# A change to a kernel

A Trainium2 kernel in raw Bass. Each change is traced through the code before it is run; then its result is given, and at the end why.

## The inputs

From the reference program:

~~~python
kernel_name = 'mk_macaron_d1_jaxref_r4_8f3172'
~~~

The reference program's inputs, by name, type and shape:

~~~text
L0_attn_x: float32 [2, 1024, 512]
L0_attn_w_qkv: float32 [1536, 512]
L0_attn_w_out: float32 [512, 512]
L0_attn_b_out: float32 [512]
L0_ffn_gate_up_proj: float32 [8, 704, 512]
L0_ffn_down_proj: float32 [8, 512, 352]
L0_ffn_router_w: float32 [8, 512]
~~~

## The kernel

This version passes the check below. Parts that the changes do not touch are left out, as marked.

~~~python
from contextlib import ExitStack, contextmanager
import concourse.bass as bass
from concourse import mybir
ALU = mybir.AluOpType
ACT = mybir.ActivationFunctionType
AX = mybir.AxisListType
F32 = mybir.dt.float32
F32R = mybir.dt.float32r
P = 128
BANK = 512
class Count:
    def __init__(self, seq, per_seq, credit=0):
        self.base, self.per_seq, self.n = seq * per_seq + credit, per_seq, 0
    def next(self, k=1):
        self.n += k
        return self.base + self.n
    def now(self):
        return self.base + self.n
    def ago(self, k):
        return self.base + (self.n - k)
@contextmanager
def looped(i, times, per_turn):
    before = [(c, c.base, c.n) for c in per_turn]
    for c, k in per_turn.items():
        c.base = c.base + i * k
    yield
    for c, base, n in before:
        assert c.n - n == per_turn[c], (c.n - n, per_turn[c])
        c.base, c.n = base, n + per_turn[c] * times
def macaron_block(nc, x, w_gu, w_dn, w_router, w_qk, w_v, w_out, b_out, expert_rows, key_blocks, out):
    D = x.shape[1]
    KC = D // P
    SEQS = 2
    TOK = x.shape[0] // SEQS
    TT = TOK // P
    HALVES = TOK // BANK
    TPH = TT // HALVES
    NE = w_router.shape[2]
    PAIRS = w_dn.shape[0]
    TILES = 2 * PAIRS
    HEADS, DH = 16, 32
    HG = P // DH
    GROUPS = HEADS // HG
    STACK = 3 * DH
    SCALE = float(DH) ** -0.5
    EPS = 1e-5
    LOOP_PAIRS = (PAIRS - 3) // 2
    assert TILES * P == expert_rows.shape[1] and PAIRS == 3 + 2 * LOOP_PAIRS and HALVES == 2
    A_UNITS = HG * (TT * HALVES + HALVES)
    MOE_AUX = TT + 1 + HALVES + TILES * HALVES
    FINISH = GROUPS * HALVES * (1 + TT)
    ATT_AUX = GROUPS * (2 * HALVES + A_UNITS + HALVES) + FINISH
    AUX = 2 * MOE_AUX + TT + ATT_AUX
    GU = 2 * TILES * HALVES
    DN = 2 * PAIRS * TT + TT
    ST = GROUPS * HALVES * TT * 2
    STEPS = GROUPS * HALVES * TT
    STEP_LINKS = 3 * (7 + TT) + 2 * 9 + GROUPS * 2 * HALVES + HEADS * 2 + GROUPS * HALVES * 3
    assert AUX % 2 == 0 and DN % 2 == 0
    with ExitStack() as ctx:
        def sb(where, name, shape, dt=F32):
            return where.enter_context(nc.sbuf_tensor(name, shape, dt))
        def sem(name):
            return ctx.enter_context(nc.semaphore(name))
# ... lines 65 to 79 left out
        with ExitStack() as moe:
# ... lines 81 to 86 left out
            gu_raw = sb(moe, "gu_raw", [P, 2, 2 * KC * P])
            gu_hi = sb(moe, "gu_hi", [P, 2, 2 * KC * P], F32R)
            gu_lo = sb(moe, "gu_lo", [P, 2, 2 * KC * P], F32R)
            h_sb = sb(moe, "h_sb", [P, 2, D])
            sb(moe, "unused", [P, 1024])
            act_hi = sb(moe, "act_hi", [P, 4, TOK], F32R)
            act_lo = sb(moe, "act_lo", [P, 4, TOK], F32R)
            sel_all = sb(moe, "sel_all", [2 * NE, TILES, P])
            logits_lo = sb(moe, "logits_lo", [P, TT, NE])
            logits = sb(moe, "logits", [P, TT, NE])
            top = sb(moe, "top", [P, TT, 1])
            shifted = sb(moe, "shifted", [P, TT, NE])
            expd = sb(moe, "expd", [P, TT, NE])
            beats = sb(moe, "beats", [P, NE, TT, NE])
            rank = sb(moe, "rank", [P, TT, NE])
            picked = sb(moe, "picked", [P, TT, NE])
            total = sb(moe, "total", [P, TT, 1])
            inv_total = sb(moe, "inv_total", [P, TT, 1])
            combine = sb(moe, "combine", [P, TT, NE])
            combine_s = sb(moe, "combine_s", [P, TT, 2 * NE], F32R)
            combineT = sb(moe, "combineT", [2 * NE, TOK], F32R)
            sel = sb(moe, "sel", [2 * NE, 2, P], F32R)
        with ExitStack() as att:
            qst, kst = [], []
            for slot in range(2):
                qst.append(sb(att, f"qst{slot}", [P, HG, TOK], F32R))
                kst.append(sb(att, f"kst{slot}", [P, HG, TOK], F32R))
            probsT = sb(att, "probsT", [P, 2, HG, BANK])
            block_out = sb(att, "block_out", [P, TT, BANK])
            v_sb = sb(att, "v_sb", [P, TT, D])
            qkT_hi = sb(att, "qkT_hi", [P, 2, BANK], F32R)
            qkT_lo = sb(att, "qkT_lo", [P, 2, BANK], F32R)
            qk_hi = sb(att, "qk_hi", [P, 2, KC, P], F32R)
            with ExitStack() as under_lo:
                qk_raw = sb(under_lo, "qk_raw", [P, 2, KC, P])
            qk_lo = sb(att, "qk_lo", [P, 2, KC, P], F32R)
            first_out = sb(att, "first_out", [P, HALVES, BANK])
# ... lines 124 to 134 left out
        gu_ps = ctx.enter_context(nc.psum_tensor("gu_ps", [P, 4, BANK], F32))
        aux_ps = ctx.enter_context(nc.psum_tensor("aux_ps", [P, 2, BANK], F32))
        dn_ps = ctx.enter_context(nc.psum_tensor("dn_ps", [P, 2, BANK], F32))
        x_in, x_out, const_in, bias_in = sem("x_in"), sem("x_out"), sem("const_in"), sem("bias_in")
        gu_in = [sem("gu_in0"), sem("gu_in1")]
        dn_in, sel_in, attn_w_in, qk_w_in = sem("dn_in"), sem("sel_in"), sem("attn_w_in"), sem("qk_w_in")
        stack_in = [sem(f"stack_in{k}") for k in range(2 * HALVES)]
        head_in = [sem(f"head_in{h}") for h in range(HG)]
# ... lines 143 to 147 left out
        attn_w_hi, qk_w_hi = sem("attn_w_hi"), sem("qk_w_hi")
# ... lines 149 to 152 left out
        out_copied = sem("out_copied")
# ... lines 154 to 156 left out
        aux_drained = sem("aux_drained")
# ... lines 158 to 160 left out
        attn_w_lo, qk_w_lo = sem("attn_w_lo"), sem("qk_w_lo")
        dn_drained = sem("dn_drained")
        below_ready, max_ready = sem("below_ready"), sem("max_ready")
        sums_drained = sem("sums_drained")
        w_ready, outT_ready = sem("w_ready"), sem("outT_ready")
        aux_full, gate_full, up_full, dn_full = sem("aux_full"), sem("gate_full"), sem("up_full"), sem("dn_full")
        scores_full, out_full, v_full = sem("scores_full"), sem("out_full"), sem("v_full")
        probs_used = sem("probs_used")
        x_rows = x.rearrange("(s t p) d -> s p t d", s=SEQS, p=P)
        out_rows = out.rearrange("(s t p) d -> s p t d", s=SEQS, p=P)
        V_AHEAD = 2
        PROJ = [(0, 0), (1, 0), (0, 1), (1, 1)]
        PROJ_STEP = {(0, 0): TT - 1, (1, 0): TT + TPH - 1, (0, 1): 2 * TT - 1, (1, 1): 2 * TT - 1}
        FIRST_STEP = 3
        def queue_bank(k):
            if MOE_AUX + TT <= k < MOE_AUX + TT + ATT_AUX:
                return gu_ps[:, 2 + k % 4, :] if k % 4 < 2 else aux_ps[:, k % 4 - 2, :]
            return aux_ps[:, k % 2, :]
        A_GAP = 4
        def a_units():
            units = []
            for h in range(HG):
                for k in range(TT * HALVES):
                    if h and k == A_GAP:
                        units += [("row", h - 1, n) for n in range(HALVES)]
                    units.append(("scores", h, k // HALVES, k % HALVES))
            return units + [("row", HG - 1, n) for n in range(HALVES)]
# ... lines 188 to 204 left out
        def last_units():
            half = GROUPS * HALVES - 1
            return [("sum", half)] + [("block", half, j) for j in range(TT)]
        def first_units():
            units = [("v", t) for t in range(TPH)] + [("proj", 0, part, n) for part, n in PROJ]
            units += [("v", t) for t in range(TPH, TPH + V_AHEAD)]
            rest = [("v", t) for t in range(TPH + V_AHEAD, TT)] + [("proj", 1, part, n) for part, n in PROJ]
            maxima = [("A", 0, u) for u in a_units()]
            for k, u in enumerate(rest):
                units += maxima[len(maxima) * k // len(rest):len(maxima) * (k + 1) // len(rest)]
                units.append(u)
            return units
        def all_units():
            order = [u for u in first_units() if u[0] != "v"]
            for st, places in enumerate(attention_steps()):
                for u in sum(places, []):
                    order.append(("A", st // (HALVES * TT) + 1, u) if u[0] in ("scores", "row") else u)
            return order + last_units()
        NUMBER = {u: k for k, u in enumerate(all_units())}
        assert len(NUMBER) == ATT_AUX
        UNIT_DMAS = 16 * 3 * HG
        STACKED = GROUPS - 1
        HEAD_DMAS = 16 * 3 * 2 * HALVES
        block = ctx.enter_context(nc.Block())
        @block.sync
        def _(sp):
            sp.sem_inc(x_out, 16)
            sp.dma_start(router_raw[:], w_router).then_inc(const_in, 16)
            sp.dma_start(key_rows[STACK:STACK + 2 * TT, :], key_blocks).then_inc(const_in, 16)
            with sp.Fori(0, SEQS) as seq:
                hi_c, lo_c = Count(seq, 2 * TILES), Count(seq, 2 * TILES)
                dhi_c, dlo_c = Count(seq, 2 * PAIRS), Count(seq, 2 * PAIRS)
                drained_c = Count(seq, AUX, 2)
                scores_c = Count(seq, ST)
                dn_c = Count(seq, DN, 2)
                def load_moe():
                    sp.dma_start(sel_all[:].rearrange("e j r -> e (j r)"), expert_rows).then_inc(sel_in, 16)
                    with sp.Fori(0, PAIRS) as i:
                        with looped(i, PAIRS, {hi_c: 2, lo_c: 2, dhi_c: 1, dlo_c: 1}):
                            for s in range(2):
                                sp.wait_ge(gu_hi_done, hi_c.next())
                                sp.wait_ge(gu_lo_done, lo_c.next())
                                sp.dma_start(gu_raw[:, s, :], w_gu[i * 2 + s]).then_inc(gu_in[s], 16)
                            sp.wait_ge(dn_hi_done, dhi_c.next())
                            sp.wait_ge(dn_lo_done, dlo_c.next())
                            sp.dma_start(dn_raw[:].rearrange("p a d -> p (a d)"), w_dn[i]).then_inc(dn_in, 16)
                sp.wait_ge(x_out, seq * 16 + 16)
                sp.dma_start(x_sb[:], x_rows[seq]).then_inc(x_in, 16)
                load_moe()
                sp.wait_ge(gu_hi_done, hi_c.now() + 2)
                sp.wait_ge(gu_lo_done, lo_c.now() + 2)
                sp.dma_start(gu_raw[:].rearrange("p a d -> p (a d)"), w_v).then_inc(attn_w_in, 16)
                before_units = drained_c.next(MOE_AUX + TT)
                for g in range(GROUPS):
                    if g == 0:
                        sp.wait_ge(aux_drained, before_units)
                        sp.dma_start(first_out[:, 0, :], b_out.partition_broadcast(P)).then_inc(bias_in, 16)
                    else:
                        sp.wait_ge(aux_drained, before_units + (NUMBER[("proj", g - 1) + PROJ[-1]] + 1))
                    sp.dma_start(qk_raw[:].rearrange("p a c f -> p (a c f)"), w_qk[g]).then_inc(qk_w_in, 16)
                    if g == 1:
                        for h in range(HG):
                            for k, (part, n) in enumerate(PROJ):
                                for r in range(3):
                                    sp.dma_start((kst if part else qst)[0][r * DH:(r + 1) * DH, h, n * BANK:(n + 1) * BANK].bitcast(F32),
                                                 block_out[h * DH:(h + 1) * DH, 2 * k + (r == 2 - part), :]).then_inc(head_in[h], 16)
                    for k, (part, n) in enumerate(PROJ if g else []):
                        sp.wait_ge(aux_drained, before_units + (NUMBER[("proj", g, part, n)] + 1))
                        for r in range(3):
                            src = qkT_lo if r == 2 - part else qkT_hi
                            for h in range(HG):
                                sp.dma_start((kst if part else qst)[g % 2][r * DH:(r + 1) * DH, h, n * BANK:(n + 1) * BANK].bitcast(F32),
                                             src[h * DH:(h + 1) * DH, k % 2, :].bitcast(F32)).then_inc(stack_in[k], 16)
                scores_c.next(ST)
                sp.wait_ge(scores_full, scores_c.now())
                sp.dma_start(gu_raw[:].rearrange("p a d -> p (a d)"), w_out).then_inc(attn_w_in, 16)
                dn_c.next(PAIRS * TT + TT)
                sp.wait_ge(dn_drained, dn_c.now())
                load_moe()
                dn_c.next(PAIRS * TT)
                sp.wait_ge(dn_drained, dn_c.now())
                sp.dma_start(out_rows[seq], x_sb[:]).then_inc(x_out, 16)
            sp.wait_ge(x_out, 16 * (SEQS + 1))
        @block.gpsimd
        def _(pool):
            nc.gpsimd.memset(ident[:], 0.0).then_inc(ident_zero, 1)
            nc.gpsimd.memset(one_col[:], 0.0).then_inc(ident_zero, 1)
            pool.wait_ge(ident_zero, 2)
            nc.gpsimd.memset(one_col[:, DH - 1:DH], 1.0).then_inc(consts_done, 1)
            nc.gpsimd.affine_select(out=ident[:], in_=ident[:], compare_op=ALU.not_equal, fill=1.0, base=0,
                                    pattern=[[-1, P]], channel_multiplier=1).then_inc(consts_done, 1)
            with pool.Fori(0, SEQS) as seq:
                drained_c = Count(seq, AUX, 2)
                drained_c.next(MOE_AUX + TT)
                pool.wait_ge(bias_in, seq * 16 + 16)
                pool.wait_ge(aux_drained, drained_c.now())
                for t in range(TT):
                    nc.gpsimd.tensor_tensor(x_sb[:, t, :], x_sb[:, t, :], first_out[:, 0, :], ALU.add).then_inc(bias_added, 1)
                first = drained_c.now()
                for half in range(GROUPS * HALVES):
                    for j in range(1, TT):
                        pool.wait_ge(aux_drained, first + (NUMBER[("block", half, j)] + 1))
                        if half or j > 1:
                            pool.wait_ge(terms_added, seq * (GROUPS * HALVES * (TT - 1)) + (half * (TT - 1) + j - 1))
                        nc.gpsimd.tensor_tensor(acc[:], acc[:], term[:, j % 2, :], ALU.add).then_inc(terms_added, 1)
        @block.scalar
        def _(act):
# ... lines 312 to 318 left out
            with act.Fori(0, SEQS) as seq:
# ... lines 320 to 330 left out
                def layer_norm():
                    act.wait_ge(var_ready, var_c.next())
                    nc.scalar.activation(ln[:, 1, :], ln[:, 0, :], ACT.Sqrt).then_inc(std_ready, 1)
                    act.wait_ge(ln_ready, ln_c.next())
                    for t in range(TT):
                        if t >= 2:
                            act.wait_ge(aux_full, full_c.next())
                        nc.scalar.activation(h_sb[:, t % 2, :], x_sb[:, t, :], ACT.Identity,
                                             scale=ln[:, 4, t:t + 1], bias=ln[:, 5, t:t + 1]).then_inc(h_ready, 1)
                    full_c.next(2)
                def split_gu(s, j):
                    act.wait_ge(gu_in[s], gin_c[s].next() * 16)
                    nc.scalar.activation(sel[:, s, :], sel_all[:, bass.ds(j, 1), :], ACT.Copy)
                    nc.scalar.activation(gu_hi[:, s, :], gu_raw[:, s, :], ACT.Copy).then_inc(gu_hi_done, 1)
# ... lines 345 to 359 left out
                def moe(split_v):
                    act.wait_ge(sel_in, sel_c.next() * 16)
                    split_gu(0, 0)
                    split_gu(1, 1)
                    layer_norm()
                    act.wait_ge(shifted_ready, shifted_c.next())
                    nc.scalar.activation(expd[:], shifted[:], ACT.Exp).then_inc(exp_ready, 1)
                    pair(0, True, first=True)
                    pair(1, True, first=True)
                    per = {gin_c[0]: 2, gin_c[1]: 2, din_c: 2, gate_c: 4 * HALVES, up_c: 4 * HALVES,
                           freed_c: 4 * HALVES, dn_c: 2 * TT}
                    with act.Fori(0, LOOP_PAIRS) as i:
                        with looped(i, LOOP_PAIRS, per):
                            for k in range(2):
                                dn_c.next(TT)
                                pair(i * 2 + 2 + k, True, s0=2 * k)
                    dn_c.next(TT)
                    pair(PAIRS - 1, False)
                    act.wait_ge(up_full, up_c.now())
                    if split_v:
                        act.wait_ge(attn_w_in, seq * 32 + 16)
                        nc.scalar.activation(gu_hi[:], gu_raw[:], ACT.Copy).then_inc(attn_w_hi, 1)
                    dn_c.next(2 * TT)
# ... lines 383 to 386 left out
                def ones_for_max(slot):
                    for h in range(HG):
                        nc.scalar.activation(kst[slot][STACK:STACK + 2 * TT, h, :].rearrange("r (j k) -> r j k", k=P),
                                             key_rows[STACK:STACK + 2 * TT, :].unsqueeze(2).to_broadcast([2 * TT, TT, P]),
                                             ACT.Copy).then_inc(ones_in_stack, 1)
                def split_qk(g):
                    act.wait_ge(qk_w_in, qin_c.next() * 16)
                    nc.scalar.activation(qk_hi[:], qk_raw[:], ACT.Copy).then_inc(qk_w_hi, 1)
                split_qk(0)
                act.wait_ge(aux_drained, drained_c.now())
                ones_for_max(0)
                nc.scalar.activation(beta[:].rearrange("p t h d -> p (t h d)"), hT_hi[:].rearrange("p c t -> p (c t)")[:, 0:TT * P],
                                     ACT.Copy, scale=0.0).then_inc(beta_zero, 1)
                act.wait_ge(beta_zero, seq + 1)
                def blocks_beta(h):
                    act.wait_ge(below_ready, below_c.next())
                    nc.scalar.activation(beta[:, :, h, 0:TT], below_max[:], ACT.Exp, scale=SCALE).then_inc(beta_ready, 1)
                def copy_block(step):
                    half, j = divmod(step, TT)
                    act.wait_ge(out_full, out_c.next())
                    if half:
                        act.wait_ge(aux_drained, drained_c.base + (drained_c.n + NUMBER[("block", half - 1, j)] + 1))
                    nc.scalar.activation(block_out[:, j, :], dn_ps[:, 0, :], ACT.Copy).then_inc(out_copied, 1)
                for u in first_units():
                    if u[0] == "v":
                        act.wait_ge(v_full, seq * TT + (u[1] + 1))
                        nc.scalar.activation(v_sb[:, u[1], :], gu_ps[:, u[1] % 2, :], ACT.Copy).then_inc(v_drained, 1)
                    if u == ("v", TT - 1):
                        ones_for_max(1)
# ... lines 416 to 419 left out
                for step, places in enumerate(attention_steps()):
                    if step < STEPS:
                        for pr in range(2):
                            act.wait_ge(scores_full, scores_c.next())
                            if pr == 0:
                                act.wait_ge(probs_used, used_c.next())
                            nc.scalar.activation(probsT[:, step % 2, 2 * pr:2 * pr + 2, :],
                                                 gu_ps[:, 0:2, :], ACT.Exp, scale=SCALE).then_inc(probs_ready, 1)
# ... lines 428 to 431 left out
                    for u in sum(places, []):
                        if u[0] == "row" and u[2] == 0:
                            blocks_beta(u[1])
                    g = step // (HALVES * TT)
                    if step == g * HALVES * TT and g + 2 < GROUPS:
                        split_qk(g + 2)
                act.wait_ge(attn_w_in, seq * 32 + 32)
                nc.scalar.activation(gu_hi[:], gu_raw[:], ACT.Copy).then_inc(attn_w_hi, 1)
                dn_c.next(TT)
                full_c.n = AUX - MOE_AUX
                moe(False)
                assert dn_c.n == DN and gate_c.n == GU and used_c.n == STEPS
        @block.vector
        def _(dve):
# ... lines 446 to 456 left out
            ins.then_inc(router_ready, 1)
            v.tensor_reduce(in_head[:], ident[:].rearrange("p (h d) -> p h d", d=DH), AX.X, ALU.add).then_inc(router_ready, 1)
            dve.wait_ge(router_ready, 2)
            v.tensor_copy(head_rows[:].rearrange("p (h d) -> p h d", d=DH),
                          in_head[:].to_broadcast([P, HG, DH])).then_inc(router_ready, 1)
            dve.wait_ge(const_in, 32)
            v.tensor_copy(router[:, :, 0:NE], router_raw[:]).then_inc(router_ready, 1)
            dve.wait_ge(router_ready, 4)
            v.tensor_tensor(router[:, :, NE:2 * NE], router_raw[:], router[:, :, 0:NE].bitcast(F32),
                            ALU.subtract).then_inc(router_ready, 1)
            with dve.Fori(0, SEQS) as seq:
                step_c = Count(seq, STEP_LINKS)
# ... lines 469 to 475 left out
                def link(ins):
                    ins.then_inc(dve_step, 1)
                    dve.wait_ge(dve_step, step_c.next())
                def aux_unit():
                    bank = queue_bank(full_c.n)
                    dve.wait_ge(aux_full, full_c.next())
                    drained_c.next()
                    return bank
# ... lines 484 to 537 left out
                def split_gu(s):
                    dve.wait_ge(gu_hi_done, ghi_c.next())
                    v.tensor_tensor(gu_lo[:, s, :], gu_raw[:, s, :], gu_hi[:, s, :].bitcast(F32),
                                    ALU.subtract).then_inc(gu_lo_done, 1)
                def evacuate(s0, split_next):
# ... lines 543 to 545 left out
                    for s in range(2):
                        for n in range(HALVES):
# ... lines 548 to 558 left out
                            v.tensor_tensor(act_lo[:, s0 + s, cols], acts[:, n, :],
                                            act_hi[:, s0 + s, cols].bitcast(F32), ALU.subtract).then_inc(act_ready, 1)
                        if split_next:
                            split_gu(s)
                def add_down():
                    for t in range(TT):
                        at = dn_c.n % 2
                        dve.wait_ge(dn_full, dn_c.next())
                        v.scalar_tensor_tensor(out=x_sb[:, t, :], in0=dn_ps[:, at, :], scalar=0.5, in1=x_sb[:, t, :],
                                               op0=ALU.mult, op1=ALU.add).then_inc(dn_drained, 1)
                def moe(split_v):
                    layer_norm()
                    split_gu(0)
                    split_gu(1)
                    route()
                    evacuate(0, True)
                    evacuate(2, True)
                    add_down()
                    per = {full_c: 4 * HALVES, drained_c: 4 * HALVES, silu_c: 4 * HALVES, up_c: 4 * HALVES,
                           acts_c: 4 * HALVES, act_hi_c: 4 * HALVES, ghi_c: 4, dhi_c: 2, dn_c: 2 * TT}
                    with dve.Fori(0, LOOP_PAIRS) as i:
                        with looped(i, LOOP_PAIRS, per):
                            evacuate(0, True)
                            add_down()
                            evacuate(2, True)
                            add_down()
                    evacuate(0, False)
                    add_down()
                    if split_v:
                        dve.wait_ge(attn_w_hi, seq * 2 + 1)
                        v.tensor_tensor(gu_lo[:], gu_raw[:], gu_hi[:].bitcast(F32), ALU.subtract).then_inc(attn_w_lo, 1)
                    add_down()
                    dve.wait_ge(dn_drained, dn_c.now() + 2)
                dve.wait_ge(x_in, seq * 16 + 16)
                moe(True)
                layer_norm()
                def split_qk():
                    dve.wait_ge(qk_w_hi, qhi_c.next())
                    v.tensor_tensor(qk_lo[:], qk_raw[:], qk_hi[:].bitcast(F32), ALU.subtract).then_inc(qk_w_lo, 1)
                split_qk()
                def proj_unit(g, part, n):
                    k = PROJ.index((part, n))
                    if g:
                        hi, lo = qkT_hi[:, k % 2, :], qkT_lo[:, k % 2, :]
                    else:
                        hi, lo = block_out[:, 2 * k, :].bitcast(F32R), block_out[:, 2 * k + 1, :]
                    if g > 1 or g and k >= 2:
                        before, quarter = divmod((g - 1) * 2 * HALVES + k - 2, 2 * HALVES)
                        dve.wait_ge(stack_in[quarter], seq * (STACKED * UNIT_DMAS) + (before + 1) * UNIT_DMAS)
                    ps = aux_unit()
                    link(v.tensor_copy(hi, ps))
                    v.tensor_tensor(lo, ps, hi.bitcast(F32), ALU.subtract).then_inc(aux_drained, 1)
                def a_unit(g, u):
                    if u[0] == "scores":
                        _, h, qt, kh = u
                        ps = aux_unit().rearrange("p (j k) -> p j k", k=P)
                        v.tensor_reduce(block_max[:, qt, kh * TPH:(kh + 1) * TPH], ps, AX.X, ALU.max).then_inc(aux_drained, 1)
                        if (qt, kh) == (TT - 1, HALVES - 1):
                            dve.wait_ge(aux_drained, drained_c.now())
                            v.tensor_scalar(neg_max[:], block_max[:], -1.0, None, ALU.mult)
                            link(v.tensor_reduce(full_max[:], block_max[:], AX.X, ALU.max))
                            if g or h:
                                dve.wait_ge(beta_ready, seq * HEADS + (g * HG + h))
                            v.tensor_tensor(below_max[:], block_max[:], full_max[:].to_broadcast([P, TT, TT]),
                                            ALU.subtract).then_inc(below_ready, 1)
                            link(v.tensor_copy(neg_max_s[:, :, :, 0], neg_max[:]))
                            v.tensor_tensor(neg_max_s[:, :, :, 1], neg_max[:], neg_max_s[:, :, :, 0].bitcast(F32),
                                            ALU.subtract).then_inc(max_ready, 1)
                    else:
                        _, h, n = u
# ... lines 629 to 631 left out
                def weights(half):
                    n = half % HALVES
                    dve.wait_ge(probs_used, seq * STEPS + (2 + (half + 1) * TT))
                    if half:
                        dve.wait_ge(terms_added, seq * (GROUPS * HALVES * (TT - 1)) + (half * (TT - 1) - 1))
                    v.tensor_tensor(term[:, 0, :], dn_ps[:, 1, :], betaT[:, n * BANK:(n + 1) * BANK],
                                    ALU.mult).then_inc(sums_drained, 1)
                    dve.wait_ge(sums_drained, seq * (GROUPS * HALVES) + (half + 2))
                    link(v.tensor_copy(w_hi[:], term[:, 0, :]))
                    v.tensor_tensor(w_lo[:], term[:, 0, :], w_hi[:].bitcast(F32), ALU.subtract).then_inc(w_ready, 1)
                def finish_unit(u):
                    if u[0] == "sum":
                        ps = aux_unit()
                        v.reciprocal(inv_sum[:], ps).then_inc(aux_drained, 1)
                        return
                    _, half, j = u
                    ps = aux_unit()
                    if j >= 3:
                        dve.wait_ge(terms_added, seq * (GROUPS * HALVES * (TT - 1)) + (half * (TT - 1) + j - 2))
                    if j == 0 and half > HALVES:
                        dve.wait_ge(outT_ready, seq * (GROUPS * HALVES) + half)
                    dve.wait_ge(out_copied, seq * STEPS + (half * TT + j + 2))
                    out = term[:, j % 2, :] if j else acc[:]
                    v.tensor_tensor(out, block_out[:, j, :], ps, ALU.mult).then_inc(aux_drained, 1)
                def split_out(src, half):
                    g, n = divmod(half, HALVES)
                    cols = slice(n * BANK, (n + 1) * BANK)
                    link(v.tensor_copy(hT_hi[:, g, cols], src))
                    v.tensor_tensor(hT_lo[:, g, cols], src, hT_hi[:, g, cols].bitcast(F32),
                                    ALU.subtract).then_inc(outT_ready, 1)
                def finish(half):
                    dve.wait_ge(terms_added, seq * (GROUPS * HALVES * (TT - 1)) + (half + 1) * (TT - 1))
                    if half == 0:
                        dve.wait_ge(bias_added, (seq + 1) * TT)
                    if half < HALVES:
                        link(v.tensor_tensor(first_out[:, half, :], acc[:], inv_sum[:], ALU.mult))
                        return
                    if half == HALVES:
                        for k in range(HALVES):
                            split_out(first_out[:, k, :], k)
                    link(v.tensor_tensor(acc[:], acc[:], inv_sum[:], ALU.mult))
                    split_out(acc[:], half)
# ... lines 674 to 678 left out
                    elif u[0] == "A":
                        a_unit(0, u[2])
                for step, places in enumerate(attention_steps()):
                    g = step // (HALVES * TT)
                    if step == g * HALVES * TT + 1 and g + 2 < GROUPS:
                        split_qk()
                    if step % TT == 1 and step > 2 * TT:
                        finish(step // TT - 2)
                    for place in range(3):
                        for u in places[place]:
                            if u[0] in ("scores", "row"):
                                a_unit(g + 1, u)
                            elif u[0] == "proj":
                                proj_unit(*u[1:])
                            elif u[0] == "beta":
                                v.tensor_copy(betaT[:, u[2] * BANK:(u[2] + 1) * BANK], aux_unit()).then_inc(aux_drained, 1)
                            else:
                                finish_unit(u)
                        if place == 1 and step and step % TT == 0:
                            weights(step // TT - 1)
                finish(GROUPS * HALVES - 2)
                for u in last_units():
                    finish_unit(u)
                finish(GROUPS * HALVES - 1)
                dve.wait_ge(attn_w_hi, seq * 2 + 2)
                v.tensor_tensor(gu_lo[:], gu_raw[:], gu_hi[:].bitcast(F32), ALU.subtract).then_inc(attn_w_lo, 1)
                dve.wait_ge(bias_added, (seq + 1) * TT)
                for t in range(TT):
                    at = dn_c.n % 2
                    dve.wait_ge(dn_full, dn_c.next())
                    v.tensor_tensor(x_sb[:, t, :], dn_ps[:, at, :], x_sb[:, t, :], ALU.add).then_inc(dn_drained, 1)
                dve.wait_ge(dn_drained, dn_c.now() + 2)
                moe(False)
                assert step_c.n == STEP_LINKS, step_c.n
                assert full_c.n == AUX and dn_c.n == DN and up_c.n == GU
        @block.tensor
        def _(pe):
            def product(ps, lhs, rhs, last=None):
                parts = [(c, a, b) for a, b in ((0, 0), (0, 1), (1, 0)) for c in range(KC)]
                for n, (c, a, b) in enumerate(parts):
                    mm = pe.matmul(ps, lhs(c, a), rhs(c, b), start=n == 0, stop=n == len(parts) - 1)
                return mm
# ... lines 721 to 723 left out
            with pe.Fori(0, SEQS) as seq:
# ... lines 725 to 735 left out
                def aux_bank():
                    k = aux_c.n
                    aux_c.next()
                    pe.wait_ge(aux_drained, aux_c.ago(2) if MOE_AUX + TT <= k < MOE_AUX + TT + ATT_AUX else aux_c.now())
                    return queue_bank(k)
                def drained(unit):
                    pe.wait_ge(aux_drained, aux_c.base + (unit + 1 + 2))
                def hT(lo, c, cols):
                    return (hT_lo if lo else hT_hi)[:, c, cols]
                def layer_norm():
                    for t in range(TT):
                        pe.wait_ge(h_ready, h_c.next())
                        ps = aux_bank()
                        for c in range(KC):
                            mm = pe.transpose(ps[:, c * P:(c + 1) * P], h_sb[:, t % 2, c * P:(c + 1) * P], ident[:])
                        mm.then_inc(aux_full, 1)
                def unit(s, n, before_combine=None):
                    sl, cols = s % 2, slice(n * BANK, (n + 1) * BANK)
                    def w(part):
                        return lambda c, lo: (gu_lo if lo else gu_hi)[:, sl, (part * KC + c) * P:(part * KC + c + 1) * P]
                    pe.wait_ge(silu_ready, gate_c.next())
                    product(gu_ps[:, n, :], w(0), lambda c, lo: hT(lo, c, cols)).then_inc(gate_full, 1)
                    if before_combine:
                        before_combine()
                    ps = aux_bank()
                    pe.matmul(ps, sel[:, sl, :], combineT[:, cols], start=True, stop=True).then_inc(aux_full, 1)
                    pe.wait_ge(acts_done, up_c.next())
                    product(gu_ps[:, 2 + n, :], w(1), lambda c, lo: hT(lo, c, cols)).then_inc(up_full, 1)
                def gate_up(s0, before_combine=None):
                    for s in range(2):
                        pe.wait_ge(gu_hi_done, ghi_c.next())
                        pe.wait_ge(gu_lo_done, glo_c.next())
                        for n in range(HALVES):
                            unit(s, n, before_combine if (s, n) == (0, 0) else None)
# ... lines 770 to 782 left out
                def moe():
                    first = aux_c.n
                    layer_norm()
                    ps = aux_bank()
                    for t in range(TT):
                        drained(first + t)
                        cols = slice(t * P, (t + 1) * P)
                        lg = ps[:, t * 2 * NE:(t + 1) * 2 * NE]
                        for c in range(KC):
                            pe.matmul(lg, hT_hi[:, c, cols], router[:, c, :], start=c == 0, stop=False)
                        for c in range(KC):
                            mm = pe.matmul(lg[:, 0:NE], hT_lo[:, c, cols], router[:, c, 0:NE], start=False, stop=c == KC - 1)
                    mm.then_inc(aux_full, 1)
                    gate_up(0, before_combine=combine_rows)
                    gate_up(2)
                    down(0)
                    per = {aux_c: 4 * HALVES, gate_c: 4 * HALVES, up_c: 4 * HALVES, ghi_c: 4, glo_c: 4,
                           dhi_c: 2, dlo_c: 2, act_c: 4 * HALVES, dn_c: 2 * TT}
                    with pe.Fori(0, LOOP_PAIRS) as i:
                        with looped(i, LOOP_PAIRS, per):
                            gate_up(0)
                            down(2)
                            gate_up(2)
                            down(0)
                    gate_up(0)
                    down(2)
                    down(0)
                def combine_rows():
                    pe.wait_ge(combine_ready, cw_c.next())
                    for n in range(HALVES):
                        ps = aux_bank()
                        for q in range(TPH):
                            mm = pe.transpose(ps[0:2 * NE, q * P:(q + 1) * P],
                                              combine_s[:, n * TPH + q, :].bitcast(F32), ident[:])
                        mm.then_inc(aux_full, 1)
                    drained(aux_c.n - 1)
# ... lines 819 to 823 left out
                def w512(c, lo):
                    w = (gu_lo if lo else gu_hi)[:].rearrange("p a (b d) -> p (a b) d", d=D)
                    return w[:, c, :]
                pe.wait_ge(silu_ready, gate_c.now() + 2)
                def v_tile(t):
                    pe.wait_ge(v_drained, seq * TT + (t + 1))
                    product(gu_ps[:, t % 2, :], lambda c, lo: hT(lo, c, slice(t * P, (t + 1) * P)), w512).then_inc(v_full, 1)
                def proj_unit(g, part, n):
                    if (part, n) == PROJ[0]:
                        pe.wait_ge(qk_w_hi, qhi_c.next())
                        pe.wait_ge(qk_w_lo, qlo_c.next())
                    ps = aux_bank()
                    product(ps, lambda c, lo: (qk_lo if lo else qk_hi)[:, part, c, :],
                            lambda c, lo: hT(lo, c, slice(n * BANK, (n + 1) * BANK))).then_inc(aux_full, 1)
# ... lines 838 to 857 left out
                def beta_unit(g, n):
                    if n == 0:
                        pe.wait_ge(beta_ready, seq * HEADS + (g + 1) * HG)
                    ps = aux_bank()
                    for c in range(TPH):
                        mm = pe.transpose(ps[:, c * P:(c + 1) * P],
                                          beta[:, n * TPH + c, :, :].rearrange("p h d -> p (h d)"), ident[:])
                    mm.then_inc(aux_full, 1)
                def finish_unit(u):
                    if u[0] == "sum":
                        pe.wait_ge(w_ready, seq * (GROUPS * HALVES) + (u[1] + 1))
                        lhs = head_rows[:]
                    else:
                        lhs = block_rows[:, u[2], :]
                    ps = aux_bank()
                    pe.matmul(ps, lhs, w_hi[:], start=True, stop=False)
                    pe.matmul(ps, lhs, w_lo[:], start=False, stop=True).then_inc(aux_full, 1)
                def probs_v(step):
                    half, kt = divmod(step, TT)
                    g = half // HALVES
                    probs_c.next(2)
                    pe.wait_ge(probs_ready, probs_c.now())
                    pe.wait_ge(out_copied, seq * STEPS + (step + 1))
                    for h in range(HG):
                        mm = pe.matmul(dn_ps[h * DH:(h + 1) * DH, 0, :], v_sb[:, kt, g * P + h * DH:g * P + (h + 1) * DH],
                                       probsT[:, step % 2, h, :], start=True, stop=True, tile_position=(0, h * DH))
                    mm.then_inc(out_full, 1)
                def row_sums(step):
                    half, kt = divmod(step, TT)
                    if kt == 0:
                        pe.wait_ge(sums_drained, seq * (GROUPS * HALVES) + (half + 1))
                    for h in range(HG):
                        mm = pe.matmul(dn_ps[h * DH:(h + 1) * DH, 1, :], one_col[:, DH - 1 - kt:2 * DH - 1 - kt],
                                       probsT[:, step % 2, h, :], start=kt == 0, stop=kt == TT - 1,
                                       tile_position=(0, h * DH))
                    mm.then_inc(probs_used, 1)
                before_units = aux_c.n
                for u in first_units():
# ... lines 896 to 902 left out
                for step, places in enumerate(attention_steps()):
# ... lines 904 to 909 left out
                    for place in range(3):
                        if place < 2 and step < STEPS:
                            pe.wait_ge(probs_ready, scores_c.next())
                            for h in (2 * place, 2 * place + 1):
                                mm = pe.matmul(gu_ps[:, h % 2, :], kst[g % 2][0:STACK + 2 * TT, h, kt * P:(kt + 1) * P],
                                               qst[g % 2][0:STACK + 2 * TT, h, n * BANK:(n + 1) * BANK], start=True, stop=True)
                            mm.then_inc(scores_full, 1)
                        if place == 2 and step:
                            row_sums(step - 1)
# ... lines 919 to 925 left out
                            else:
                                finish_unit(u)
                        if place == 0 and step:
                            probs_v(step - 1)
                for u in last_units():
                    finish_unit(u)
                drained(aux_c.n - 1)
                pe.wait_ge(attn_w_hi, seq * 2 + 2)
                pe.wait_ge(attn_w_lo, seq * 2 + 2)
                pe.wait_ge(outT_ready, (seq + 1) * (GROUPS * HALVES))
                for t in range(TT):
                    at = dn_c.n % 2
                    pe.wait_ge(dn_drained, dn_c.next())
                    product(dn_ps[:, at, :], lambda c, lo: hT(lo, c, slice(t * P, (t + 1) * P)), w512).then_inc(dn_full, 1)
                moe()
                assert aux_c.n == AUX and dn_c.n == DN and up_c.n == GU
    return nc
def kernel(L0_attn_x, L0_attn_w_qkv, L0_attn_w_out, L0_attn_b_out, L0_ffn_gate_up_proj, L0_ffn_down_proj,
           L0_ffn_router_w):
    import numpy as np
    import concourse.bacc as bacc
    from concourse.bass_utils import run_bass_kernel_spmd
    def own(a):
        return np.ascontiguousarray(a)
    shape = L0_attn_x.shape
    D = shape[-1]
    KC = D // P
    E, H2, _ = L0_ffn_gate_up_proj.shape
    H = H2 // 2
    TILES = E * H // P
# ... lines 956 to 966 left out
    expert_rows = np.tile(np.equal(np.arange(E)[:, None], rows[None, :]), (2, 1)).astype(np.float32)
# ... lines 968 to 973 left out
    args = [nc.dram_tensor(n, a.shape, F32, kind="ExternalInput").ap() for n, a in arrays.items()]
    out = nc.dram_tensor("out", arrays["x"].shape, F32, kind="ExternalOutput").ap()
# ... lines 976 to 979 left out
~~~

## The check

Each version is built for the chip and then run in the instruction-level simulator with its race detector on. The run must end, and the outputs must be finite and agree with the reference within bounds. A version can fail by a data race, a semaphore race, a deadlock, NaN or inf, wrong values, a read of memory that it has not written, or a refusal by the build. The simulator fills memory that was never written with NaN and refuses most reads of bytes that still belong to an earlier tile.

## Change 1, to the kernel above

~~~diff
--- before.py
+++ after.py
@@ -92,6 +92,7 @@
             act_hi = sb(moe, "act_hi", [P, 4, TOK], F32R)
             act_lo = sb(moe, "act_lo", [P, 4, TOK], F32R)
             sel_all = sb(moe, "sel_all", [2 * NE, TILES, P])
+            sel = sb(moe, "sel", [2 * NE, 2, P], F32R)
             logits_lo = sb(moe, "logits_lo", [P, TT, NE])
             logits = sb(moe, "logits", [P, TT, NE])
             top = sb(moe, "top", [P, TT, 1])
@@ -105,7 +106,6 @@
             combine = sb(moe, "combine", [P, TT, NE])
             combine_s = sb(moe, "combine_s", [P, TT, 2 * NE], F32R)
             combineT = sb(moe, "combineT", [2 * NE, TOK], F32R)
-            sel = sb(moe, "sel", [2 * NE, 2, P], F32R)
         with ExitStack() as att:
             qst, kst = [], []
             for slot in range(2):
@@ -114,6 +114,11 @@
             probsT = sb(att, "probsT", [P, 2, HG, BANK])
             block_out = sb(att, "block_out", [P, TT, BANK])
             v_sb = sb(att, "v_sb", [P, TT, D])
+            with ExitStack() as under_qk:
+                wo_hi = sb(under_qk, "wo_hi", [P, KC, D], F32R)
+                with ExitStack() as under_lo:
+                    wo_raw = sb(under_lo, "wo_raw", [P, KC, D])
+                wo_lo = sb(under_qk, "wo_lo", [P, KC, D], F32R)
             qkT_hi = sb(att, "qkT_hi", [P, 2, BANK], F32R)
             qkT_lo = sb(att, "qkT_lo", [P, 2, BANK], F32R)
             qk_hi = sb(att, "qk_hi", [P, 2, KC, P], F32R)
@@ -168,6 +173,7 @@
         probs_used = sem("probs_used")
         x_rows = x.rearrange("(s t p) d -> s p t d", s=SEQS, p=P)
         out_rows = out.rearrange("(s t p) d -> s p t d", s=SEQS, p=P)
+        WO_STEP = (GROUPS - 1) * HALVES * TT + 1
         V_AHEAD = 2
         PROJ = [(0, 0), (1, 0), (0, 1), (1, 1)]
         PROJ_STEP = {(0, 0): TT - 1, (1, 0): TT + TPH - 1, (0, 1): 2 * TT - 1, (1, 1): 2 * TT - 1}
@@ -224,7 +230,9 @@
         assert len(NUMBER) == ATT_AUX
         UNIT_DMAS = 16 * 3 * HG
         STACKED = GROUPS - 1
-        HEAD_DMAS = 16 * 3 * 2 * HALVES
+        HEAD_DMAS = 16 * 3 * 2
+        def first_slot(part, lo, n):
+            return (part * 2 + lo) * HALVES + n
         block = ctx.enter_context(nc.Block())
         @block.sync
         def _(sp):
@@ -235,10 +243,10 @@
                 hi_c, lo_c = Count(seq, 2 * TILES), Count(seq, 2 * TILES)
                 dhi_c, dlo_c = Count(seq, 2 * PAIRS), Count(seq, 2 * PAIRS)
                 drained_c = Count(seq, AUX, 2)
-                scores_c = Count(seq, ST)
                 dn_c = Count(seq, DN, 2)
+                def load_sel():
+                    sp.dma_start(sel_all[:].rearrange("e j r -> e (j r)"), expert_rows).then_inc(sel_in, 16)
                 def load_moe():
-                    sp.dma_start(sel_all[:].rearrange("e j r -> e (j r)"), expert_rows).then_inc(sel_in, 16)
                     with sp.Fori(0, PAIRS) as i:
                         with looped(i, PAIRS, {hi_c: 2, lo_c: 2, dhi_c: 1, dlo_c: 1}):
                             for s in range(2):
@@ -250,6 +258,7 @@
                             sp.dma_start(dn_raw[:].rearrange("p a d -> p (a d)"), w_dn[i]).then_inc(dn_in, 16)
                 sp.wait_ge(x_out, seq * 16 + 16)
                 sp.dma_start(x_sb[:], x_rows[seq]).then_inc(x_in, 16)
+                load_sel()
                 load_moe()
                 sp.wait_ge(gu_hi_done, hi_c.now() + 2)
                 sp.wait_ge(gu_lo_done, lo_c.now() + 2)
@@ -264,10 +273,12 @@
                     sp.dma_start(qk_raw[:].rearrange("p a c f -> p (a c f)"), w_qk[g]).then_inc(qk_w_in, 16)
                     if g == 1:
                         for h in range(HG):
-                            for k, (part, n) in enumerate(PROJ):
+                            for part in range(2):
                                 for r in range(3):
-                                    sp.dma_start((kst if part else qst)[0][r * DH:(r + 1) * DH, h, n * BANK:(n + 1) * BANK].bitcast(F32),
-                                                 block_out[h * DH:(h + 1) * DH, 2 * k + (r == 2 - part), :]).then_inc(head_in[h], 16)
+                                    at = first_slot(part, r == 2 - part, 0)
+                                    sp.dma_start((kst if part else qst)[0][r * DH:(r + 1) * DH, h, :].bitcast(F32),
+                                                 block_out[h * DH:(h + 1) * DH, at:at + HALVES, :].rearrange("p a b -> p (a b)")
+                                                 ).then_inc(head_in[h], 16)
                     for k, (part, n) in enumerate(PROJ if g else []):
                         sp.wait_ge(aux_drained, before_units + (NUMBER[("proj", g, part, n)] + 1))
                         for r in range(3):
@@ -275,12 +286,11 @@
                             for h in range(HG):
                                 sp.dma_start((kst if part else qst)[g % 2][r * DH:(r + 1) * DH, h, n * BANK:(n + 1) * BANK].bitcast(F32),
                                              src[h * DH:(h + 1) * DH, k % 2, :].bitcast(F32)).then_inc(stack_in[k], 16)
-                scores_c.next(ST)
-                sp.wait_ge(scores_full, scores_c.now())
-                sp.dma_start(gu_raw[:].rearrange("p a d -> p (a d)"), w_out).then_inc(attn_w_in, 16)
+                sp.dma_start(wo_raw[:].rearrange("p c d -> p (c d)"), w_out).then_inc(attn_w_in, 16)
+                sp.wait_ge(probs_used, seq * STEPS + (2 + STEPS))
+                load_sel()
+                load_moe()
                 dn_c.next(PAIRS * TT + TT)
-                sp.wait_ge(dn_drained, dn_c.now())
-                load_moe()
                 dn_c.next(PAIRS * TT)
                 sp.wait_ge(dn_drained, dn_c.now())
                 sp.dma_start(out_rows[seq], x_sb[:]).then_inc(x_out, 16)
@@ -435,8 +445,11 @@
                     g = step // (HALVES * TT)
                     if step == g * HALVES * TT and g + 2 < GROUPS:
                         split_qk(g + 2)
-                act.wait_ge(attn_w_in, seq * 32 + 32)
-                nc.scalar.activation(gu_hi[:], gu_raw[:], ACT.Copy).then_inc(attn_w_hi, 1)
+                    if step == WO_STEP:
+                        act.wait_ge(attn_w_in, seq * 32 + 32)
+                        for quarter in stack_in:
+                            act.wait_ge(quarter, (seq + 1) * (STACKED * UNIT_DMAS))
+                        nc.scalar.activation(wo_hi[:], wo_raw[:], ACT.Copy).then_inc(attn_w_hi, 1)
                 dn_c.next(TT)
                 full_c.n = AUX - MOE_AUX
                 moe(False)
@@ -601,7 +614,7 @@
                     if g:
                         hi, lo = qkT_hi[:, k % 2, :], qkT_lo[:, k % 2, :]
                     else:
-                        hi, lo = block_out[:, 2 * k, :].bitcast(F32R), block_out[:, 2 * k + 1, :]
+                        hi, lo = block_out[:, first_slot(part, 0, n), :].bitcast(F32R), block_out[:, first_slot(part, 1, n), :]
                     if g > 1 or g and k >= 2:
                         before, quarter = divmod((g - 1) * 2 * HALVES + k - 2, 2 * HALVES)
                         dve.wait_ge(stack_in[quarter], seq * (STACKED * UNIT_DMAS) + (before + 1) * UNIT_DMAS)
@@ -682,6 +695,9 @@
                     g = step // (HALVES * TT)
                     if step == g * HALVES * TT + 1 and g + 2 < GROUPS:
                         split_qk()
+                    if step == WO_STEP + 1:
+                        dve.wait_ge(attn_w_hi, seq * 2 + 2)
+                        v.tensor_tensor(wo_lo[:], wo_raw[:], wo_hi[:].bitcast(F32), ALU.subtract).then_inc(attn_w_lo, 1)
                     if step % TT == 1 and step > 2 * TT:
                         finish(step // TT - 2)
                     for place in range(3):
@@ -699,11 +715,10 @@
                 finish(GROUPS * HALVES - 2)
                 for u in last_units():
                     finish_unit(u)
-                finish(GROUPS * HALVES - 1)
-                dve.wait_ge(attn_w_hi, seq * 2 + 2)
-                v.tensor_tensor(gu_lo[:], gu_raw[:], gu_hi[:].bitcast(F32), ALU.subtract).then_inc(attn_w_lo, 1)
                 dve.wait_ge(bias_added, (seq + 1) * TT)
                 for t in range(TT):
+                    if t == 2:
+                        finish(GROUPS * HALVES - 1)
                     at = dn_c.n % 2
                     dve.wait_ge(dn_full, dn_c.next())
                     v.tensor_tensor(x_sb[:, t, :], dn_ps[:, at, :], x_sb[:, t, :], ALU.add).then_inc(dn_drained, 1)
@@ -929,14 +944,16 @@
                             probs_v(step - 1)
                 for u in last_units():
                     finish_unit(u)
-                drained(aux_c.n - 1)
                 pe.wait_ge(attn_w_hi, seq * 2 + 2)
                 pe.wait_ge(attn_w_lo, seq * 2 + 2)
-                pe.wait_ge(outT_ready, (seq + 1) * (GROUPS * HALVES))
                 for t in range(TT):
+                    if t % TPH == 0:
+                        pe.wait_ge(outT_ready, seq * (GROUPS * HALVES) + (GROUPS * HALVES - 1 + t // TPH))
                     at = dn_c.n % 2
                     pe.wait_ge(dn_drained, dn_c.next())
-                    product(dn_ps[:, at, :], lambda c, lo: hT(lo, c, slice(t * P, (t + 1) * P)), w512).then_inc(dn_full, 1)
+                    product(dn_ps[:, at, :], lambda c, lo: hT(lo, c, slice(t * P, (t + 1) * P)),
+                            lambda c, lo: (wo_lo if lo else wo_hi)[:, c, :]).then_inc(dn_full, 1)
+                drained(aux_c.n - 1)
                 moe()
                 assert aux_c.n == AUX and dn_c.n == DN and up_c.n == GU
     return nc
~~~

### Trace

1. Hunks in order.
 - `sel` moves to just after `sel_all` in the moe overlay.
 - `wo_hi`, and `wo_raw`/`wo_lo` at one shared address, are overlaid on `qkT_hi`, `qkT_lo`, `qk_hi` and `qk_raw`/`qk_lo`.
 - `WO_STEP`, `HEAD_DMAS` and `first_slot` are new or altered.
 - SP: `load_sel` is split from `load_moe`. The head DMAs are merged over both halves. w_out goes to `wo_raw`. The second moe load waits on `probs_used` instead of `dn_drained`.
 - ACT: the `wo_hi` copy moves to step `WO_STEP`.
 - DVE: group 0 uses `first_slot`. `wo_lo` is made at `WO_STEP + 1`. The last `finish` moves to t == 2 of the output drain.
 - PE: `drained(aux_c.n - 1)` moves behind the output products. The `outT_ready` wait is split in two. The products read `wo_*`.

2. Sizes. `w512` and BANK give D = 512 and KC = 4. HALVES = 2 gives TOK = 1024, TT = 8, TPH = 4. GROUPS = 4, STEPS = 64, WO_STEP = 49. `wo_hi` takes 4*512*4 = 8 KiB, which is `qkT_hi` plus `qkT_lo` (4 KiB each). `wo_raw` takes 8 KiB, which is `qk_hi` plus `qk_raw`/`qk_lo`. The overlay adds no space.

3. Can the w_out DMA hit live `qk_hi`/`qk_lo`? SP has just waited in g = 3, k = 3 on `NUMBER[("proj", g, part, n)] + 1`, the last projection. DVE drains it after PE's reads, so all projections have read their weights. Closed. The `wo_hi` copy overwrites stack DMA sources, but ACT waits for every `stack_in` at `(seq + 1) * (STACKED * UNIT_DMAS)`. Each quarter gets 3 groups * 12 DMAs * 16 = 576 = 3*192, so that is the full count. Closed.

4. `wo_lo` is an elementwise subtract onto the bytes of `wo_raw`, with equal offsets and fp32 width. DVE waits on `attn_w_hi` at `seq*2+2`, and PE waits for both halves. `attn_w_in` reaches 16 for w_v and 32 for w_out. ACT consumed the 16 before `split_qk(0)`, on which the projections depend, so the two DMAs do not overlap on that semaphore.

5. Head DMAs. `first_slot(part, lo, n)` gives part 0: hi 0,1 and lo 2,3; part 1: hi 4,5 and lo 6,7. For (0, r=2) SP reads `block_out[..., 2:4, :]` as 1024 contiguous values into `qst[0][64:96, h, :]`; r = 0 and r = 1 read 0:2. For part 1, r = 1 takes slots 6:8. Each head gets 2*3 DMAs = 96 = HEAD_DMAS. The PE line consuming `head_in` is left out; the constant matches the full count.

6. Early moe load. SP waits for `seq*STEPS + 66`, the value `weights(7)` uses for the last `row_sums`. The last `row_sums` follows the last score products and `probs_v`, and the Trainium skill says matmuls start and complete in program order. So `qst`, `kst`, `probsT` and `v_sb` are read out by then. `block_out` is still live for the last blocks. Whether `sel_all` and `sel` land beside it depends on lines 81 to 86, which are left out, so it is not decided here.

7. Last `finish` at t == 2. PE t = 0..3 reads hT columns 0..511 after `outT_ready >= seq*8+7`, i.e. halves 0..6. `finish(7)` writes only group 3, columns 512..1023. PE t = 4 waits for 8. DVE drains t = 0 and 1 first, which needs only PE t = 0 and 1. PE t = 2 and 3 need those drains. There is no cycle, and the `link` total is unchanged.

8. The moved `drained(aux_c.n - 1)`. Which accesses did it order besides the aux banks? Before, it waited for the last block unit. DVE drains that unit after `dve.wait_ge(out_copied, seq * STEPS + (half * TT + j + 2))`, with half = 7, j = 7: `seq*64 + 65`. That value is met only when `copy_block(63)` has read `dn_ps[:, 0, :]`. The first output product writes `dn_ps[:, at, :]` with `at = dn_c.n % 2`, and dn_c.n = PAIRS*8 is even, so it writes bank 0.

9. What now stands between `copy_block(63)` on ACT and PE's t = 0 write to bank 0?
 - `probs_v(63)` waits for `seq*64 + 64`, which covers the copy of step 62 only, since that is the copy before its own write.
 - `attn_w_hi` and `attn_w_lo` come from steps 49 and 50.
 - `outT_ready` at 7 comes from `finish(6)`, issued before the last units.
 - `dn_drained` at t = 0 is met by drains of the first moe.
 - The "sum" unit waits on `w_ready` for half 7. That covers DVE's read of bank 1 in `weights(7)`, not ACT's read of bank 0.

10. Do the last units' own `aux_bank` waits cover it? In the attention range the wait is `aux_c.ago(2)`: for unit k it demands k-1, hence k-3 drained units beyond the credit of 2. For block 7 as the last unit this means drains through block 3. Block 3 waits for `out_copied >= 56+3+2 = 61`, the copy of step 59. The copies of steps 60..62 are covered by `probs_v(63)`. The copy of step 63 is covered by nothing printed. Blocks 4..7, the last of which would cover it, are now awaited only after the eight products.

11. Could another chain reach it? Pool waits on aux drains, and PE does not wait on Pool here. SP's load feeds ACT and is not awaited by PE before t = 0. PE at t = 4 waits for `outT_ready` 8, which implies all blocks drained, but the t = 0 write has gone by. ACT needs only `out_full` for step 63 to start its copy. In time the copy likely ends during the `weights` chain, but that is not an order. The Trainium skill's PSUM page says engines are to be semaphore-guarded by bank and quadrant, and here both touch all of bank 0.

12. The aux banks after the move: `moe()` still begins after `drained(aux_c.n - 1)`, so the change from four banks to two stays guarded. The output products use `dn_ps` only.

13. Weighing. The overlays, counts and progress close, apart from the unseen placement of `sel_all`. One order is lost: ACT's read of `dn_ps[:, 0, :]` for step 63 against PE's t = 0 output product. The missing order is the same on every schedule, though an actual overlap is not certain. The forecast is a data race on that PSUM bank.

Verdict before the run: it fails with a data race (chance of passing: 27 in 100).

### Result

The version failed with a data race.

~~~text
PsumBankConflict: PSUM bank conflict (core 0): PE WRITE(dn_ps) and the earlier Activation READ(dn_ps) both use PSUM bank 6, partitions 0-31, and nothing orders them: the earlier instruction is Activation instruction #349 and engine PE is only synchronized with Activation instructions through #348.
Prior Instruction I-2330 : ACT Activation wait:S[aux_drained]>=R[Activation_tmp_2327] out=[dt.float32@block_out_set+3584:[[4096, 128], [1, 512]]] in=[dt.float32@dn_ps_set:[[1024, 128], [1, 512]], 0, 1, 0] func=ActivationFunctionType.Copy  update:S[out_copied]++1
Current Instruction I-11679 :  PE Matmult wait:S[dn_drained]>=R[PE_tmp_11676] out=[dt.float32@dn_ps_set:[[1024, 128], [1, 512]]] in=[dt.float32r@wo_hi_set:[[2048, 128], [1, 512]], dt.float32r@hT_hi_set:[[4096, 128], [1, 128]]] start_tensor_calc=True stop_tensor_calc=False tile_size=(128, 128) tile_position=(0, 0) 
~~~

## Trying a fix

Steps 8 to 11 found this fault. The message's ACT read of `dn_ps` into `block_out`, #349, is `copy_block(63)`, and its PE write is the t = 0 output product. PE is synchronized only through #348. PE must wait for `out_copied` at `(seq + 1) * STEPS + 1`, the count that block 7 already uses.

~~~diff
--- before.py
+++ after.py
@@ -947,4 +947,5 @@
                 pe.wait_ge(attn_w_hi, seq * 2 + 2)
                 pe.wait_ge(attn_w_lo, seq * 2 + 2)
+                pe.wait_ge(out_copied, (seq + 1) * STEPS + 1)
                 for t in range(TT):
                     if t % TPH == 0:
~~~

The new wait is met only after the copy of step 63, so ACT's last read of bank 0 precedes PE's write. That copy needs only `out_full` from `probs_v(63)` and a drain of an earlier half, so no cycle forms, and no count or space total changes. `drained(aux_c.n - 1)` stays behind the products as intended. The remaining risk is a hidden fault of the early load, since the placement of `sel_all` and `sel` over live attention tiles rests on left-out lines. Chance of passing: 84 in 100.

The patched version passed the check.

The pass confirms that the order which the patch adds ends the race. It cures the fault; the patched version was not run on a chip. It gives up the overlap of the last block copy with the first output products and keeps the rest of the change. "PE must wait for `out_copied`" is too strong: `drained(aux_c.n - 1)` back ahead of the products would also order them, but undoes that move. No printed line shows a second place to mend.

## Why change 1 failed

The deciding rule, from the message and the Trainium skill's PSUM page, is that two engines must be ordered on a bank and quadrant. Before the change `drained(aux_c.n - 1)` protected these lines, because DVE drains the last block only after the last copy. On a chip an overlap would raise `PSUM_COLLISION` and mostly corrupt the read; a late copy would read overwritten data. Whether they overlap in time is not run.

The trace in hindsight. The forecast was right. Steps 8 to 10 decided it: the moved wait, the even bank and the 64 against 65 count all recount correctly.

Step 10 is false in "Blocks 4..7, the last of which would cover it, are now awaited only after the eight products". PE's `dn_drained` wait at t = 2 needs DVE's t = 0 addition (the start value of PE's `dn_c` is in a left-out line, so this is likely), and that addition is issued after the block 7 drain. `outT_ready` 8 at t = 4 covers the drain in any case, as step 11 notes. The t = 0 product precedes both and hits bank 0.

Step 11 is false in "ACT needs only `out_full` for step 63 to start its copy". For half = 7, `copy_block` also waits on `aux_drained` for `NUMBER[("block", half - 1, j)] + 1`, the drain of block 7 of half 6. It holds the copy back and orders nothing on PE, so the forecast stands.

Step 6 left the placement of `sel_all` and `sel` open on left-out lines. The patched version keeps that load and passes, which settles it for the simulator.

To carry over. When a wait on one semaphore is moved later past PSUM accesses, list every access by another engine that its producer had itself waited for, and check by count that each one on the same bank and quadrant is still ordered before the first access that now precedes the wait.
